# A change to a kernel

A Trainium2 kernel in Tile for eight cores. Each change is traced through the code before it is run; then its result is given, and at the end why.

## The inputs

From the reference program:

~~~python
kernel_name = 'mk_seq_preln_d1_jaxref_r4_629980'
~~~

The reference program's inputs, by name, type and shape, before any split over the cores:

~~~text
L0_attn_hidden_states: bfloat16 [4, 1024, 512]
L0_attn_q_w: bfloat16 [512, 512]
L0_attn_q_b: bfloat16 [512]
L0_attn_k_w: bfloat16 [512, 512]
L0_attn_k_b: bfloat16 [512]
L0_attn_v_w: bfloat16 [512, 512]
L0_attn_v_b: bfloat16 [512]
L0_attn_o_w: bfloat16 [512, 512]
L0_attn_o_b: bfloat16 [512]
L0_ffn_gating_w: bfloat16 [512, 8]
L0_ffn_w1: bfloat16 [8, 512, 2048]
L0_ffn_b1: bfloat16 [8, 2048]
L0_ffn_w2: bfloat16 [8, 2048, 512]
L0_ffn_b2: bfloat16 [8, 512]
~~~

## The kernel

This version passes the check below. Parts that the changes do not touch are left out, as marked.

~~~python
import concourse.bass as bass
import concourse.tile as tile
from concourse import mybir
from concourse.libnrt import PhysicalAddress
from concourse.masks import make_identity
from concourse.replica_groups import logical_to_physical_core_id
BF = mybir.dt.bfloat16
F32 = mybir.dt.float32
I32 = mybir.dt.int32
U32 = mybir.dt.uint32
ALU = mybir.AluOpType
ACT = mybir.ActivationFunctionType
AX = mybir.AxisListType
P = 128
NC = 8
ALL = [list(range(8))]
CAP = 1280
NT = CAP // P
ROUNDS = [(0, 512), (512, 896), (896, 1152), (1152, 1280)]
LAST = ROUNDS[3][0]
ENG = mybir.EngineType
def input_shard_spec():
    core = ("core_a", "core_b", "hbm")
    return {
        "L0_attn_hidden_states": (("core_a", "core_b"), "hbm", None),
        "L0_ffn_w1": (core, None, None),
        "L0_ffn_b1": (core, None),
        "L0_ffn_w2": (core, None, None),
        "L0_ffn_b2": (core, None),
    }
def _peer(arm, r):
    return logical_to_physical_core_id(arm.logical - arm.logical % NC + r, arm.node_id_4)
def kernel(tc, ins, outs):
# ... lines 34 to 37 left out
    with ExitStack() as ctx:
        sb = ctx.enter_context(tc.sbuf_pool(name="sb", bufs=1))
# ... lines 40 to 42 left out
        at = at_cm.__enter__()
        ps = ctx.enter_context(tc.psum_pool(name="ps", bufs=6))
        ps2 = ctx.enter_context(tc.psum_pool(name="ps2", bufs=2))
        pid_v = nc.vector.partition_id()
        ctx.enter_context(tc.manual_schedule(engines={ENG.PE, ENG.DVE, ENG.Activation}))
        fin_all = sb.tile([P, 4, 8, 512], BF, name="fin_all")
        x_sb = at.tile([P, 4, 512], BF, name="x_sb")
        nc.sync.dma_start(out=x_sb[:], in_=x_in[0].rearrange("(i p) d -> p i d", p=P))
        kb1 = at.tile([2, 512], BF, name="kb1")
        nc.vector.memset(kb1[:], 1.0)
        wnat = {}
        wn_all = at.tile([P, 4, 4, 512], BF, name="wn_all")
        def load_w(n):
            wnat[n] = wn_all[:, len(wnat)]
            nc.sync.dma_start(
                out=wnat[n], in_=ins[f"L0_attn_{n}_w"][:, :].rearrange("(o p) d -> p o d", p=P))
# ... lines 59 to 61 left out
        vb = at.tile([P, 512], BF, name="vb")
        nc.sync.dma_start(out=vb[:], in_=ins["L0_attn_v_b"][:].unsqueeze(0).broadcast_to([P, 512]))
        load_w("q")
        qb_bf = sb.tile([P, 4], BF, name="qb_bf")
        nc.sync.dma_start(out=qb_bf[:], in_=ins["L0_attn_q_b"][:].rearrange("(m p) -> p m", p=P))
        gw = sb.tile([P, 4, 8], BF, name="gw")
        nc.sync.dma_start(out=gw[:], in_=ins["L0_ffn_gating_w"][:, :].rearrange("(c p) e -> p c e", p=P))
        ob_bf = sb.tile([P, 4], BF, name="ob_bf")
        nc.sync.dma_start(out=ob_bf[:], in_=ins["L0_attn_o_b"][:].rearrange("(m p) -> p m", p=P))
        load_w("o")
        obrow = at.tile([1, 512], BF, name="obrow")
        nc.sync.dma_start(out=obrow[:], in_=ins["L0_attn_o_b"][:].unsqueeze(0))
        b1_bf = sb.tile([P, 16], BF, name="b1_bf")
        nc.sync.dma_start(out=b1_bf[:], in_=ins["L0_ffn_b1"][0].rearrange("(m p) -> p m", p=P))
        b2_bf = sb.tile([P, 512], BF, name="b2_bf")
        nc.sync.dma_start(out=b2_bf[:], in_=ins["L0_ffn_b2"][:, :].broadcast_to([P, 512]))
        w1 = sb.tile([P, 4, 2048], BF, name="w1")
        nc.sync.dma_start(out=w1[:], in_=ins["L0_ffn_w1"][0].rearrange("(c p) h -> p c h", p=P))
        w2 = sb.tile([P, 16, 512], BF, name="w2")
        ones = sb.tile([P, P], BF, name="ones")
        nc.vector.memset(ones[:], 1.0)
        neghalf = sb.tile([P, 4], F32, name="neghalf")
        nc.vector.memset(neghalf[:], -0.5)
        ident = sb.tile([P, P], BF, name="ident")
        make_identity(nc, ident[:])
        eps6 = sb.tile([P, 1], F32, name="eps6")
        nc.vector.memset(eps6[:], 1e-6)
        neg1 = sb.tile([P, 1], F32, name="neg1")
        nc.vector.memset(neg1[:], -1.0)
        warm = ps2.tile([P, P], F32, name="warm", tag="s")
        for _ in range(28):
            nc.tensor.matmul(warm[:], lhsT=ones[:], rhs=ones[:], start=True, stop=True)
        warm_a = wk.tile([P, 4], F32, name="warm_a")
        nc.scalar.activation(out=warm_a[:], in_=neghalf[:], func=ACT.Exp)
        vaug = at.tile([P, 4, 16, 33], BF, name="vaug")
        nc.vector.memset(vaug[:, :, :, 32:33], 1.0)
        bd = at.tile([P, 4, P], BF, name="bd")
        nc.vector.memset(bd[:], 0.0)
        bdz = at.tile([P, 4, P], BF, name="bdz")
        nc.vector.memset(bdz[:], 0.0)
        ecnt = [0]
        def evac(out_ap, in_ap):
            ecnt[0] += 1
            if ecnt[0] % 2:
                nc.scalar.copy(out=out_ap, in_=in_ap)
            else:
                nc.vector.tensor_copy(out=out_ap, in_=in_ap)
        wT = {}
        def w_transpose(n, engines):
            wT[n] = at.tile([P, 4, 512], BF, name="wT_" + n)
            for c in range(4):
                pt = ps.tile([P, 4, P], BF, name="pt", tag="mm")
                for o in range(4):
                    nc.tensor.transpose(pt[:, o, :], wnat[n][:, o, c * P:(c + 1) * P], ident[:])
                if engines[c] == "a":
                    nc.scalar.copy(out=wT[n][:, c, :], in_=pt[:].rearrange("p a b -> p (a b)"))
                else:
                    nc.vector.tensor_copy(out=wT[n][:, c, :], in_=pt[:].rearrange("p a b -> p (a b)"))
        xrT = at.tile([P, 4, 512], BF, name="xrT")
        xnT = at.tile([P, 4, 512], BF, name="xnT")
        xns = [at.tile([P, 512], BF, name=f"xn{i}") for i in range(4)]
        mv1 = sb.tile([P, 4, 2], F32, name="mv1")
        ve1 = sb.tile([P, 4], F32, name="ve1")
        rs1 = sb.tile([P, 4], F32, name="rs1")
        def st1(i):
            st = wk.tile([P, 6], F32, name="ln_st")
            nc.vector.bn_stats(out=st[:], in_=x_sb[:, i, :])
            nc.vector.bn_aggr(out=mv1[:, i, :], in_=st[:])
        def rstd(rs, ve, mv, i, n):
            nc.vector.tensor_scalar(out=ve[:, i:i + n], in0=mv[:, i:i + n, 1], scalar1=1e-5, scalar2=None, op0=ALU.add)
            nc.gpsimd.tensor_tensor(out=rs[:, i:i + n], in0=ve[:, i:i + n], in1=neghalf[:, 0:n], op=ALU.pow)
        def xn1(i):
            nc.vector.tensor_scalar(out=xns[i][:], in0=x_sb[:, i, :], scalar1=mv1[:, i, 0:1], scalar2=rs1[:, i:i + 1],
                                    op0=ALU.subtract, op1=ALU.mult)
        def xt(i, src, dst, e):
            pt = ps.tile([P, 4, P], BF, name="pt", tag="mm")
            for c in range(4):
                nc.tensor.transpose(pt[:, c, :], src[:, c * P:(c + 1) * P], ident[:])
            if e == "a":
                nc.scalar.copy(out=dst[:, :, i * P:(i + 1) * P], in_=pt[:])
            else:
                nc.vector.tensor_copy(out=dst[:, :, i * P:(i + 1) * P], in_=pt[:])
        for i in range(4):
            xt(i, x_sb[:, i, :], xrT, "a")
        st1(0); rstd(rs1, ve1, mv1, 0, 1); st1(1); rstd(rs1, ve1, mv1, 1, 1)
        xn1(0)
        w_transpose("k", "adad")
        xn1(1); st1(2); rstd(rs1, ve1, mv1, 2, 1); xt(0, xns[0], xnT, "a"); st1(3); rstd(rs1, ve1, mv1, 3, 1)
        xt(1, xns[1], xnT, "a"); xn1(2); xn1(3)
        upper = sb.tile([P, P], BF, name="upper")
        nc.gpsimd.affine_select(out=upper[:], in_=ones[:], pattern=[[1, P]], compare_op=ALU.is_gt,
                                fill=0.0, base=0, channel_multiplier=-1)
        iota_i = sb.tile([P, P], I32, name="iota_i")
        nc.gpsimd.iota(iota_i[:], pattern=[[1, P]], base=0, channel_multiplier=0)
        iota8 = sb.tile([P, 4, 8], F32, name="iota8")
        nc.gpsimd.tensor_copy(out=iota8[:], in_=iota_i[:, 0:8].unsqueeze(1).broadcast_to([P, 4, 8]))
        notfirst = sb.tile([P, 8, 32], F32, name="notfirst")
        nc.gpsimd.memset(notfirst[:], 1.0)
        nc.gpsimd.memset(notfirst[:, :, 0:1], 0.0)
        iota_s = sb.tile([32, CAP], F32, name="iota_s")
        sval = sb.tile([P, NT], F32, name="sval")
        kw = dict(allow_small_or_imprecise_dtypes=True)
        for n0, n1 in ROUNDS[:3]:
            nt = (n1 - n0) // P
            nc.gpsimd.iota(iota_s[:, n0:n1], pattern=[[1, nt], [nt, P]], base=n0, channel_multiplier=0, **kw)
            nc.gpsimd.iota(sval[:, n0 // P:n1 // P], pattern=[[1, nt]], base=n0, channel_multiplier=nt, **kw)
        nc.gpsimd.iota(iota_s[:, LAST:], pattern=[[1, 2], [2, 64]], base=LAST, channel_multiplier=0, **kw)
        for h in range(2):
            nc.gpsimd.iota(sval[64 * h:64 * h + 64, NT - 1:], pattern=[[0, 1]], base=LAST + h, channel_multiplier=2, **kw)
        smax = sb.tile([P, 8], F32, name="smax")
        for g in range(4):
            nc.gpsimd.memset(smax[:, 2 * g:2 * g + 2], float(ROUNDS[g][1] - 1))
        tab = sb.tile([32, 132], BF, name="tab")
        ti = sb.tile([32, 2], I32, name="ti")
        nc.gpsimd.iota(ti[:, 0:1], pattern=[[0, 1]], base=0, channel_multiplier=1)
        qb = sb.tile([P, 4], F32, name="qb")
        nc.gpsimd.tensor_copy(out=qb[:], in_=qb_bf[:])
        qb1 = sb.tile([P, 4], F32, name="qb1")
        nc.gpsimd.tensor_scalar(out=qb1[:], in0=qb[:], scalar1=1.0, scalar2=None, op0=ALU.add)
        b1 = sb.tile([P, 16], F32, name="b1")
        nc.gpsimd.tensor_copy(out=b1[:], in_=b1_bf[:])
        W1s = sb.tile([32, 8, 32], BF, name="W1s")
        own_e = sb.tile([32, 4], BF, name="own_e")
        def consts():
            nc.vector.tensor_scalar(out=ti[:, 1:2], in0=ti[:, 0:1], scalar1=3, scalar2=None, op0=ALU.bitwise_and)
            nc.gpsimd.tensor_copy(out=tab[:, 129:130], in_=ti[:, 1:2])
            nc.vector.tensor_tensor(out=ti[:, 0:1], in0=ti[:, 0:1], in1=ti[:, 1:2], op=ALU.subtract)
            nc.gpsimd.tensor_scalar(out=tab[:, 128:129], in0=ti[:, 0:1], scalar1=128.0, scalar2=None, op0=ALU.mult)
            nc.gpsimd.memset(W1s[:], 0.0)
            nc.vector.tensor_copy(out=own_e[:].unsqueeze(2),
                                  in_=ident[0:32, 0:32].rearrange("k (i e) -> k i e", e=8)[:, :, bass.ds(pid_v, 1)])
            for c in range(8):
                nc.gpsimd.tensor_copy(out=W1s[:, c, 4 * c:4 * c + 4], in_=own_e[:])
        kp = at.tile([P, 4, 512], BF, name="kp", tag="kp")
        obb = at.tile([P, 4, P], BF, name="obb")
        nc.gpsimd.tensor_copy(out=obb[:], in_=ob_bf[:].unsqueeze(2).broadcast_to([P, 4, P]))
        for i in range(4):
            pk = ps.tile([P, 512], F32, name="pk", tag="mm")
            for c in range(4):
                nc.tensor.matmul(pk[:], lhsT=xnT[:, c, i * P:(i + 1) * P], rhs=wT["k"][:, c, :],
                                 start=(c == 0), stop=False)
            nc.tensor.matmul(pk[:], lhsT=ones[0:2, :], rhs=kb1[:], start=False, stop=True)
            e = wk.tile([P, 512], BF, name="elu_e")
            nc.scalar.activation(out=e[:], in_=pk[:], func=ACT.Exp, bias=neg1[:])
            nc.vector.scalar_tensor_tensor(out=kp[:, i, :], in0=e[:], scalar=1.0, in1=pk[:], op0=ALU.min, op1=ALU.max)
            if i == 0:
                w_transpose("v", "aada")
                xt(2, xns[2], xnT, "a"); xt(3, xns[3], xnT, "d")
            if i == 1:
                consts()
            pv = ps.tile([P, 512], F32, name="pv", tag="mm")
            for c in range(4):
                nc.tensor.matmul(pv[:], lhsT=xnT[:, c, i * P:(i + 1) * P], rhs=wT["v"][:, c, :],
                                 start=(c == 0), stop=(c == 3))
            nc.vector.tensor_tensor(out=vaug[:, i, :, 0:32], in0=pv[:].rearrange("p (h e) -> p h e", h=16),
                                    in1=vb[:].rearrange("p (h e) -> p h e", h=16), op=ALU.add)
        w_transpose("q", "adad")
        kv = at.tile([32, 16 * 33], BF, name="kv")
        for g in range(2):
            pkv = ps2.tile([32, 8, 33], F32, name="pkv", tag="s")
            for h in range(8):
                hh = g * 8 + h
                for i in range(4):
                    nc.tensor.matmul(pkv[:, h, :], lhsT=kp[:, i, hh * 32:(hh + 1) * 32], rhs=vaug[:, i, hh, :],
                                     start=(i == 0), stop=(i == 3))
            nc.vector.tensor_copy(out=kv[:, g * 264:(g + 1) * 264], in_=pkv[:].rearrange("p a b -> p (a b)"))
        kv_all = at.tile([32, 8, 16 * 33], BF, name="kv_all")
        with tc.collective(replica_groups=ALL, shared_outs=[kv_all[:]], sems=1) as cc:
            inc = cc.remote_dma_broadcast_einops(kv_all[:], kv[:], remote_sem=cc.sems[0], repeat="R p f -> S p R f")
            cc.wait_inc(cc.sems[0], inc, acquire=[kv_all[:]])
        pgs = ps2.tile([P, 8], F32, name="pgs", tag="s")
        for c in range(4):
            nc.tensor.matmul(pgs[:], lhsT=ones[:], rhs=gw[:, c, :], start=(c == 0), stop=(c == 3))
        gmean = at.tile([P, 8], F32, name="gmean")
        nc.vector.tensor_scalar(out=gmean[:], in0=pgs[:], scalar1=1.0 / 512, scalar2=None, op0=ALU.mult)
        gwf = at.tile([P, 4, 8], F32, name="gwf")
        nc.vector.tensor_tensor(out=gwf[:], in0=gw[:], in1=gmean[:].unsqueeze(1).broadcast_to([P, 4, 8]), op=ALU.subtract)
        gwc = [at.tile([P, 4, 8], BF, name=f"gwc{j}") for j in range(2)]
        nc.vector.tensor_copy(out=gwc[0][:], in_=gwf[:])
        nc.vector.tensor_tensor(out=gwc[1][:], in0=gwf[:], in1=gwc[0][:], op=ALU.subtract)
        qpT = at.tile([P, 4, 512], BF, name="qpT")
        for m in range(4):
            pq = ps.tile([P, 512], F32, name="pq", tag="mm")
            for c in range(4):
                nc.tensor.matmul(pq[:], lhsT=wT["q"][:, c, m * P:(m + 1) * P], rhs=xnT[:, c, :],
                                 start=(c == 0), stop=(c == 3))
            e = wk.tile([P, 512], BF, name="elu_e")
            nc.scalar.activation(out=e[:], in_=pq[:], func=ACT.Exp, bias=qb[:, m:m + 1])
            e1 = wk.tile([P, 512], BF, name="elu_r")
            nc.vector.tensor_scalar(out=e1[:], in0=e[:], scalar1=1.0, scalar2=None, op0=ALU.min)
            nc.vector.scalar_tensor_tensor(out=qpT[:, m, :], in0=pq[:], scalar=qb1[:, m:m + 1], in1=e1[:],
                                           op0=ALU.add, op1=ALU.max)
        nc.scalar.dma_start(out=w2[:], in_=ins["L0_ffn_w2"][0].rearrange("(c p) d -> p c d", p=P))
        w_transpose("o", "adad")
        pwg = ps2.tile([P, 4, 8], F32, name="pwg", tag="s")
        for c in range(4):
            for j in range(2):
                for o in range(4):
                    nc.tensor.matmul(pwg[:, c, :], lhsT=wnat["o"][:, o, c * P:(c + 1) * P], rhs=gwc[j][:, o, :],
                                     start=(j == 0 and o == 0), stop=(j == 1 and o == 3))
        wgs = [at.tile([P, 4, 8], BF, name=f"wg{j}") for j in range(2)]
        nc.vector.tensor_copy(out=wgs[0][:], in_=pwg[:])
        nc.vector.tensor_tensor(out=wgs[1][:], in0=pwg[:], in1=wgs[0][:], op=ALU.subtract)
        plx = ps2.tile([P, 5, 8], F32, name="plx", tag="s")
        for i in range(5):
            for j in range(2):
                for c in range(4):
                    nc.tensor.matmul(plx[:, i, :], lhsT=obb[:, c, :] if i == 4 else xrT[:, c, i * P:(i + 1) * P],
                                     rhs=gwc[j][:, c, :], start=(j == 0 and c == 0), stop=(j == 1 and c == 3))
        lgx = at.tile([P, 5, 8], F32, name="lgx")
        nc.vector.tensor_copy(out=lgx[:], in_=plx[:])
        nc.vector.tensor_tensor(out=lgx[:, 0:4], in0=lgx[:, 0:4], in1=lgx[:, 4:5].broadcast_to([P, 4, 8]), op=ALU.add)
        kvs = at.tile([32, 4, 4, 33], F32, name="kvs")
        pair = pid_v // 2
        kv_pair = kv_all[:].rearrange("p (a b) f -> p a b f", b=2)
        nc.vector.tensor_tensor(out=kvs[:].rearrange("p a b c -> p (a b c)").unsqueeze(1),
                                in0=kv_pair[:, bass.ds(pair, 1), 0, :],
                                in1=kv_pair[:, bass.ds(pair, 1), 1, :], op=ALU.add)
        for r in range(4):
            nc.vector.tensor_copy(out=bd[32 * r:32 * r + 32, :, 32 * r:32 * r + 32], in_=kvs[:, :, r, 0:32])
            nc.scalar.copy(out=bdz[32 * r:32 * r + 32, :, 32 * r:32 * r + 32],
                           in_=kvs[:, :, r, 32:33].broadcast_to([32, 4, 32]))
        aT = at.tile([P, 4, 512], BF, name="aT", tag="kp")
        xnb = at.tile([P, 4, 512], BF, name="xnb")
        pk = sb.tile([P, 4, 262], I32, name="pk")
        mv2 = sb.tile([P, 4, 2], F32, name="mv2")
        rs2 = sb.tile([P, 4], F32, name="rs2")
        ve2 = sb.tile([P, 4], F32, name="ve2")
        zs = at.tile([P, 2, 512], F32, name="zs", tag="wT_k")
        mx = sb.tile([P, 4, 8], F32, name="mx")
        mi = sb.tile([P, 4, 8], U32, name="mi")
        nm = sb.tile([P, 4], F32, name="nm")
        nmr = sb.tile([P, 4], F32, name="nmr")
        Xall = nc.dram_tensor("Xall", [8, P, 4, 512], BF)
        nz = [ps.tile([P, 512], F32, name=f"nz{j}", tag="mm") for j in range(2)]
        nz += [ps2.tile([P, 512], F32, name=f"nz{j}", tag="s") for j in (2, 3)]
        def heads(m):
            pn, pz = nz[2 * (m % 2)], nz[2 * (m % 2) + 1]
            nc.tensor.matmul(pz[:], lhsT=bdz[:, m, :], rhs=qpT[:, m, :], start=True, stop=True)
            nc.tensor.matmul(pn[:], lhsT=bd[:, m, :], rhs=qpT[:, m, :], start=True, stop=True)
            zz = zs[:, m % 2, :]
            nc.scalar.activation(out=zz, in_=pz[:], func=ACT.Identity, bias=eps6[:])
            nc.vector.reciprocal(out=zz, in_=zz)
            nc.vector.tensor_tensor(out=aT[:, m, :], in0=pn[:], in1=zz, op=ALU.mult)
        heads(0); heads(1)
        po_t = [ps.tile([P, 512], F32, name="po", tag="mm") for i in range(4)]
        for i in range(4):
            nc.tensor.matmul(po_t[i][:], lhsT=ones[0:1, :], rhs=obrow[:], start=True, stop=False)
            nc.tensor.matmul(po_t[i][:], lhsT=ident[:], rhs=x_sb[:, i, :], start=False, stop=False)
        def oproj(m):
            for i in range(4):
                nc.tensor.matmul(po_t[i][:], lhsT=aT[:, m, i * P:(i + 1) * P], rhs=wT["o"][:, m, :],
                                 start=False, stop=(m == 3))
        def stat2(i):
            st = wk.tile([P, 6], F32, name="ln_st")
            nc.vector.bn_stats(out=st[:], in_=po_t[i][:])
            nc.vector.bn_aggr(out=mv2[:, i, :], in_=st[:])
        def rs_2(i):
            nc.vector.tensor_scalar(out=nm[:, i:i + 2], in0=mv2[:, i:i + 2, 0], scalar1=-1.0, scalar2=None, op0=ALU.mult)
            rstd(rs2, ve2, mv2, i, 2)
            nc.gpsimd.tensor_tensor(out=nmr[:, i:i + 2], in0=nm[:, i:i + 2], in1=rs2[:, i:i + 2], op=ALU.mult)
        def xn2(i):
            nc.scalar.activation(out=xnb[:, i, :], in_=po_t[i][:], func=ACT.Identity, scale=rs2[:, i:i + 1],
                                 bias=nmr[:, i:i + 1])
        def s6(i):
            nc.scalar.copy(out=pk[:].bitcast(BF)[:, i, 0:512], in_=po_t[i][:])
        oproj(0); heads(2); oproj(1); heads(3); oproj(2); oproj(3)
        plg = ps2.tile([P, 4, 8], F32, name="plg", tag="s")
        for i in range(4):
            for j in range(2):
                for c in range(4):
                    nc.tensor.matmul(plg[:, i, :], lhsT=aT[:, c, i * P:(i + 1) * P], rhs=wgs[j][:, c, :],
                                     start=(j == 0 and c == 0), stop=(j == 1 and c == 3))
        stat2(0); stat2(1); rs_2(0); xn2(0); xn2(1)
        lg = sb.tile([P, 4, 8], F32, name="lg")
        nc.vector.tensor_tensor(out=lg[:], in0=plg[:], in1=lgx[:, 0:4], op=ALU.add)
        for i in range(4):
            nc.vector.max(out=mx[:, i, :], in_=lg[:, i, :])
        for i in range(4):
            nc.vector.max_index(out=mi[:, i, :], in_max=mx[:, i, :], in_values=lg[:, i, :])
        mif = sb.tile([P, 4, 2], F32, name="mif")
        nc.vector.tensor_copy(out=mif[:], in_=mi[:, :, 0:2])
        ohb = sb.tile([P, 2, 4, 8], F32, name="ohb")
        nc.vector.tensor_tensor(out=ohb[:], in0=iota8[:].unsqueeze(1).broadcast_to([P, 2, 4, 8]),
                                in1=mif[:].rearrange("p i k -> p k i").unsqueeze(3).broadcast_to([P, 2, 4, 8]), op=ALU.is_equal)
        oh = [ohb[:, 0], ohb[:, 1]]
        sel = sb.tile([P, 32], BF, name="sel")
        nc.vector.tensor_tensor(out=sel[:].rearrange("p (i e) -> p i e", i=4), in0=oh[0], in1=oh[1], op=ALU.add)
        pst = ps2.tile([32, P], BF, name="pst", tag="s")
        nc.tensor.transpose(pst[:], sel[:], ident[:])
        cumT = sb.tile([32, P], BF, name="cumT")
        nc.vector.tensor_tensor_scan(out=cumT[:], data0=ones[0:32, :], data1=pst[:], initial=0.0, op0=ALU.mult, op1=ALU.add)
        cum_all = sb.tile([32, 8, P], BF, name="cum_all")
        stat2(2); stat2(3); rs_2(2); xn2(2); xn2(3)
        md = sb.tile([P, 4, 8], F32, name="md")
        nc.vector.tensor_tensor(out=md[:], in0=mx[:], in1=mx[:, :, 0:1].broadcast_to([P, 4, 8]), op=ALU.subtract)
        nc.vector.tensor_tensor(out=md[:], in0=md[:], in1=rs2[:].unsqueeze(2).broadcast_to([P, 4, 8]), op=ALU.mult)
        W2s = sb.tile([32, 8, 32], BF, name="W2s")
        nc.vector.tensor_tensor_scan(out=W2s[:].rearrange("p a b -> p (a b)"),
                                     data0=notfirst[0:32].rearrange("p a b -> p (a b)"),
                                     data1=W1s[:].rearrange("p a b -> p (a b)"), initial=0.0, op0=ALU.mult, op1=ALU.add)
        nc.vector.tensor_tensor(out=W2s[:], in0=W2s[:], in1=W1s[:], op=ALU.subtract)
        for i in range(4):
            s6(i)
        ex = sb.tile([P, 4, 8], F32, name="ex")
        nc.scalar.activation(out=ex[:], in_=md[:], func=ACT.Exp)
        ssum = sb.tile([P, 4], F32, name="ssum")
        nc.vector.tensor_reduce(out=ssum[:], in_=ex[:], axis=AX.X, op=ALU.add)
        rsum = sb.tile([P, 4], F32, name="rsum")
        nc.vector.reciprocal(out=rsum[:], in_=ssum[:])
        g = sb.tile([P, 4, 2], F32, name="g")
        nc.vector.tensor_tensor(out=g[:], in0=ex[:, :, 0:2], in1=rsum[:].unsqueeze(2).broadcast_to([P, 4, 2]), op=ALU.mult)
        gs = sb.tile([P, 4], F32, name="gs")
        nc.vector.tensor_reduce(out=gs[:], in_=g[:], axis=AX.X, op=ALU.add)
        nc.vector.tensor_scalar(out=gs[:], in0=gs[:], scalar1=1e-8, scalar2=None, op0=ALU.add)
        gr = sb.tile([P, 4], F32, name="gr")
        nc.vector.reciprocal(out=gr[:], in_=gs[:])
        wgt = sb.tile([P, 4, 2], F32, name="wgt")
# ... lines 380 to 391 left out
        pbase = ps2.tile([32, 1], F32, name="pbase", tag="s")
        for c in range(8):
            nc.tensor.matmul(pbase[:], lhsT=W2s[:, c, :], rhs=cum_all[:, c, 127:128], start=(c == 0), stop=(c == 7))
        ptab = ps2.tile([32, 128], F32, name="ptab", tag="s")
        for c in range(8):
            nc.tensor.matmul(ptab[:], lhsT=W1s[:, c, :], rhs=cum_all[:, c, :], start=(c == 0), stop=(c == 7))
        bT = sb.tile([32, 1], F32, name="bT")
        nc.vector.tensor_copy(out=bT[:], in_=pbase[:])
        bTi = sb.tile([32, 2], I32, name="bTi")
        nc.vector.tensor_copy(out=bTi[:, 0:1], in_=pbase[:])
        nc.scalar.copy(out=tab[:, 0:128], in_=ptab[:])
        eT = sb.tile([32, 1], F32, name="eT")
# ... lines 404 to 407 left out
        ohT = sb.tile([32, CAP], BF, name="ohT")
        geT = sb.tile([32, CAP], BF, name="geT")
        grow = sb.tile([P, NT], I32, name="grow")
        IG = ((0, 1), (1, 4), (4, 7), (7, 10))
        pxs = {}
        def idx1(q):
            t0, t1 = IG[q]
            cs = slice(t0 * P, t1 * P)
            nc.vector.tensor_scalar(out=geT[:, cs], in0=iota_s[:, cs], scalar1=bT[:], scalar2=None, op0=ALU.is_ge)
            nc.vector.scalar_tensor_tensor(out=ohT[:, cs], in0=iota_s[:, cs], scalar=eT[:], in1=geT[:, cs],
                                           op0=ALU.is_lt, op1=ALU.mult)
            px = ps.tile([P, 3, 132], F32, name="px", tag="mm")
            for t in range(t0, t1):
                nc.tensor.matmul(px[:, t - t0, :], lhsT=ohT[:, t * P:(t + 1) * P], rhs=tab[:], start=True, stop=True)
            pxs[q] = px
        def idx2(q):
# ... lines 424 to 426 left out
            rr = wk.tile([P, 3], F32, name="rr")
            nc.vector.tensor_reduce(out=rr[:, 0:n], in_=px[:, 0:n, 130:132], axis=AX.X, op=ALU.add)
            f = wk.tile([P, 3], F32, name="fr")
            nc.vector.tensor_reduce(out=f[:, 0:n], in_=px[:, 0:n, 128:130], axis=AX.X, op=ALU.add)
            nc.vector.tensor_tensor(out=rr[:, 0:n], in0=sval[:, t0:t1], in1=rr[:, 0:n], op=ALU.subtract)
            cn = wk.tile([P, 3], F32, name="cn")
            for j in range(n):
                junk = wk.tile([P, P], BF, name="junk")
# ... lines 435 to 438 left out
        def keep_warm(n):
            pw = ps.tile([P, 512], F32, name="pw", tag="mm")
            for _ in range(n):
                nc.tensor.matmul(pw[:, 0:P], lhsT=ones[:], rhs=ones[:], start=True, stop=True)
# ... lines 443 to 448 left out
        for T in range(NT):
            xg = ff.tile([P, 512], BF, name=f"xg{T}")
# ... lines 451 to 453 left out
        xT = ff.tile([P, 4, CAP], BF, name="xT")
        hT = ff.tile([P, 16, CAP], BF, name="hT")
        y = ff.tile([P, NT, 512], BF, name="y")
        X1all = nc.dram_tensor("X1all", [8, P, 4, 262], I32)
        Y = nc.dram_tensor("Yall", [8, CAP, 512], BF)
        Yr = Y[:, :, :].rearrange("r s d -> (r s) d")
        YA = [Y[:, n0:n1, :].rearrange("r (p t) d -> r p (t d)", p=P) for n0, n1 in ROUNDS[:3]]
        YB = Y[:, LAST:CAP, :].rearrange("r (q h) d -> r q (h d)", h=2)
        of = out[:, :, :].rearrange("b s d -> (b s) d").rearrange("(g j p) d -> p g j d", p=P, j=8)
        pc = ff.tile([P, 4, 2, 260], I32, name="pc")
        rowc = sb.tile([P, 4, 2, 2], I32, name="rowc")
        wc = sb.tile([P, 4, 2, 2], F32, name="wc")
        ylast = ff.tile([64, 2, 512], BF, name="ylast")
        pid_s = nc.sync.partition_id()
        def tr(T):
            pt = ps.tile([P, 4, P], BF, name="pt", tag="mm")
            for d in range(4):
                nc.tensor.transpose(pt[:, d, :], xgs[T][:, d * P:(d + 1) * P], ident[:])
            evac(xT[:, :, T * P:(T + 1) * P], pt[:])
        def ffn1(n0, n1, only=""):
            n = n1 - n0
            for hc in range(16):
                ph = ps.tile([P, 512], F32, name="ph", tag="mm")
                for d in range(4):
                    nc.tensor.matmul(ph[:, 0:n], lhsT=w1[:, d, hc * P:(hc + 1) * P], rhs=xT[:, d, n0:n1],
                                     start=(d == 0), stop=(d == 3))
                if hc % 2 or only == "a":
                    nc.scalar.activation(out=hT[:, hc, n0:n1], in_=ph[:, 0:n], func=ACT.Relu, bias=b1[:, hc:hc + 1])
                else:
                    nc.vector.tensor_scalar(out=hT[:, hc, n0:n1], in0=ph[:, 0:n], scalar1=b1[:, hc:hc + 1], scalar2=0.0,
                                            op0=ALU.add, op1=ALU.max)
        def ffn2(t):
            py = ps.tile([P, 512], F32, name="py", tag="mm")
            if t == NT - 1:
                nc.tensor.matmul(py[:], lhsT=ones[0:1, :], rhs=b2_bf[0:1, :], start=True, stop=False)
            for hc in range(16):
                nc.tensor.matmul(py[:], lhsT=hT[:, hc, t * P:(t + 1) * P], rhs=w2[:, hc, :],
                                 start=(hc == 0 and t < NT - 1), stop=(hc == 15))
            if t < NT - 1:
                nc.vector.tensor_tensor(out=y[:, t, :], in0=py[:], in1=b2_bf[:], op=ALU.add)
            else:
                nc.vector.tensor_copy(out=ylast[:, 0, :], in_=py[0:64, :])
                nc.scalar.copy(out=ylast[:, 1, :], in_=py[64:128, :])
        for g in range(4):
            for j in range(0, 8, 2):
                nc.gpsimd.memset(fin_all[:, g, j:j + 2], 0.0)
        dmask = sb.tile([32, 8, 8, 4], BF, name="dmask")
        nc.vector.tensor_tensor(
            out=dmask[:],
            in0=ident[0:32, 0:32].rearrange("k (i e) -> k e i", e=8).unsqueeze(2).broadcast_to([32, 8, 8, 4]),
            in1=cum_all[:, :, 127:128].rearrange("k c o -> k o c").unsqueeze(3).broadcast_to([32, 8, 8, 4]), op=ALU.mult)
        tr(0); ffn1(0, P, "a")
        ptot = ps2.tile([P, 256], F32, name="ptot", tag="s")
        nc.tensor.matmul(ptot[:], lhsT=ones[0:32, :], rhs=dmask[:].rearrange("k e c i -> k (e c i)"), start=True, stop=True)
        cum = sb.tile([P, 8, 32], F32, name="cum")
        nc.vector.tensor_tensor_scan(out=cum[:].rearrange("p a b -> p (a b)"), data0=notfirst[:].rearrange("p a b -> p (a b)"),
                                     data1=ptot[:], initial=0.0, op0=ALU.mult, op1=ALU.add)
        base = sb.tile([P, 8, 32], F32, name="base")
        nc.vector.tensor_tensor(out=base[:].rearrange("p a b -> p (a b)"), in0=cum[:].rearrange("p a b -> p (a b)"),
                                in1=ptot[:], op=ALU.subtract)
        ppos = ps2.tile([P, 32], F32, name="ppos", tag="s")
        nc.tensor.matmul(ppos[:], lhsT=upper[:], rhs=sel[:], start=True, stop=True)
        slo = sb.tile([P, 4, 8], F32, name="slo")
        nc.vector.tensor_copy(out=slo[:], in_=base[:, :, bass.ds(pid_v * 4, 4)].rearrange("p e i -> p i e"))
        nc.vector.tensor_tensor(out=slo[:], in0=slo[:], in1=ppos[:].rearrange("p (i e) -> p i e", e=8), op=ALU.add)
        slot = sb.tile([P, 4, 2], F32, name="slot")
        for k in range(2):
            tmp = sb.tile([P, 4, 8], F32, name=f"sltmp{k}")
            nc.vector.tensor_tensor(out=tmp[:], in0=slo[:], in1=oh[k], op=ALU.mult)
            nc.vector.tensor_reduce(out=slot[:, :, k], in_=tmp[:], axis=AX.X, op=ALU.add)
        valid = sb.tile([P, 4, 2], F32, name="valid")
        nc.vector.tensor_scalar(out=valid[:], in0=slot[:], scalar1=float(CAP), scalar2=None, op0=ALU.is_lt)
        nc.vector.tensor_tensor(out=wgt[:], in0=wgt[:], in1=valid[:], op=ALU.mult)
        scap = sb.tile([P, 1], F32, name="scap")
        nc.vector.tensor_copy(out=scap[:], in_=smax[:, bass.ds(pid_v, 1)])
        for cap, c0 in ((scap[:], 256), (float(CAP - 1), 260)):
            sm = sb.tile([P, 4, 2], F32, name=f"sm{c0}")
# ... lines 531 to 533 left out
        late = sb.tile([P, 3, 8], F32, name="late")
# ... lines 535 to 537 left out
        flag = sb.tile([P, 1], F32, name="flag")
        nc.vector.tensor_reduce(out=flag[:], in_=late[:].rearrange("p g e -> p (g e)"), axis=AX.X, op=ALU.add)
        flag_i = sb.tile([P, 1], I32, name="flag_i")
        nc.vector.tensor_copy(out=flag_i[:], in_=flag[:])
        nc.vector.tensor_copy(out=pk[:].bitcast(F32)[:, :, 258:260], in_=wgt[:])
        with tc.collective(replica_groups=ALL, shared_outs=[X1all[:, :, :, :], Y[:, :, :], fin_all[:]], sems=10) as cc:
            def send_y(g):
                t0, t1 = ROUNDS[g][0] // P, ROUNDS[g][1] // P
                if g < 3:
                    cc.remote_dma_broadcast_einops(YA[g],
                                                   y[:, t0:t1, :].rearrange("p t d -> p (t d)"),
                                                   remote_sem=cc.sems[1 + g], repeat="R p f -> S R p f",
                                                   local_sem=cc.sems[9])
                else:
                    cc.remote_dma_broadcast_einops(YB, ylast[:].rearrange("p t d -> p (t d)"),
                                                   remote_sem=cc.sems[1 + g], repeat="R p f -> S R p f",
                                                   local_sem=cc.sems[9])
            def wait_y(g):
                t0, t1 = ROUNDS[g][0] // P, ROUNDS[g][1] // P
                cc.wait_inc(cc.sems[1 + g], 16, acquire=[YA[g] if g < 3 else YB])
            gts, fins = {}, {}
            def unpack():
                nc.gpsimd.tensor_copy(out=rowc[:], in_=pc[:, :, :, 256:258])
                nc.gpsimd.tensor_copy(out=wc[:], in_=pc[:].bitcast(F32)[:, :, :, 258:260])
            def gather(g, which=((0, 0), (0, 1), (1, 0), (1, 1))):
                for i, k in which:
                    gk = gp.tile([P, 512], BF, name=f"gk{i}{k}", bufs=1)
                    nc.gpsimd.indirect_dma_start(out=gk[:], out_offset=None, in_=Yr,
                                                 in_offset=bass.IndirectOffsetOnAxis(ap=rowc[:, g, i, k:k + 1], axis=0))
                    gts[g, i, k] = gk
            def combine(g, rows=(0, 1)):
                if 0 in rows:
                    fins[g] = gp.tile([P, 2, 512], BF, name="fin", bufs=2)
                fin = fins[g]
                for i in rows:
                    acc = gp.tile([P, 512], F32, name="acc", bufs=2)
                    nc.vector.scalar_tensor_tensor(out=acc[:], in0=gts[g, i, 0][:], scalar=wc[:, g, i, 0:1],
                                                   in1=pc[:].bitcast(BF)[:, g, i, 0:512], op0=ALU.mult, op1=ALU.add)
                    nc.vector.scalar_tensor_tensor(out=fin[:, i, :], in0=gts[g, i, 1][:], scalar=wc[:, g, i, 1:2], in1=acc[:],
                                                   op0=ALU.mult, op1=ALU.add)
            def send_fin(g):
                fin = fins[g]
                for arm in tc.SwitchCoreId([ENG.Pool], n=128):
                    me = arm.logical % NC
                    if me < 4:
                        pa = PhysicalAddress.from_phys(_peer(arm, 0), node_id=arm.node_id_4)
                        cc.remote_dma(fin_all[:, g, 2 * me:2 * me + 2, :], fin[:], remote_sem=cc.sems[5 + g],
                                      pid=pa.pnc, routing_id=pa.rid, dma_engine_mask=0xFFFF)
                    if me == 0:
                        cc.wait_inc(cc.sems[5 + g], 64, acquire=[fin_all[:, g]])
            def store(g):
                for j in range(8):
                    nc.sync.dma_start(out=of[:, g, j, :], in_=fin_all[:, g, j])
# ... lines 591 to 626 left out
            store(2); store(3)
            cc.wait_inc(cc.sems[9], 4 * nc.gpsimd.remote_dma_broadcast_local_sem_inc,
                        acquire_for_writing=[y[:], ylast[:]], block_collective=True)
        with tc.If(nc.values_load(flag_i[0:1, 0:1], engines=[ENG.Pool, ENG.DVE, ENG.SP], min_val=0, max_val=24) != 0):
            for t in range(32):
                pf = gp.tile([P, 262], I32, name="pf", bufs=1)
                nc.sync.dma_start(out=pf[:], in_=X1all[t // 4, :, t % 4, :])
                rf = gp.tile([P, 2], I32, name="rf", bufs=2)
                nc.gpsimd.tensor_copy(out=rf[:], in_=pf[:, 260:262])
                gt = []
                for k in range(2):
                    gk = gp.tile([P, 512], BF, name=f"gk{t % 2}{k}", bufs=1)
# ... lines 639 to 641 left out
                acc = gp.tile([P, 512], F32, name="acc", bufs=2)
                nc.vector.scalar_tensor_tensor(out=acc[:], in0=gt[0][:], scalar=pf[:].bitcast(F32)[:, 258:259],
                                               in1=pf[:].bitcast(BF)[:, 0:512], op0=ALU.mult, op1=ALU.add)
                fin = gp.tile([P, 512], BF, name="finf", bufs=1)
# ... lines 646 to 649 left out
~~~

## The check

Each version is built for the chip and then run in the instruction-level simulator with its race detector on. The run must end, and the outputs must be finite and agree with the reference within bounds. A version can fail by a data race, a semaphore race, a deadlock, NaN or inf, wrong values, a read of memory that it has not written, or a refusal by the build. The simulator fills memory that was never written with NaN and refuses most reads of bytes that still belong to an earlier tile. Tile gives a tile its slot at its first write; tiles of one tag take their slots in the order in which the code first writes them, while other ready work may be reordered; a deadlock over slots is found when the kernel is built. The race detector takes semaphore waits and drains, with what follows from them, as order. Queue order serves between TensorE's matmuls and transposes, except in the row-tile case below; on another engine it does not order a compute instruction's write after an earlier compute instruction's read, whatever the distance. It also counts as data races, when nothing orders them, two engines on one PSUM bank and 32-partition quadrant, reads included; two matmuls from different row tiles of one tiling mode into one bank and quadrant; and two Pool instructions in which different Q7 cores both read or both write the same 16 partitions, the cores being counted from each operand's start partition. A wait on an engine's compute instruction covers its earlier compute instructions. Most reads of SBUF or PSUM bytes last written under another tensor's name are refused, padding included.

## Change 1, to the kernel above

~~~diff
--- before.py
+++ after.py
@@ -84,8 +84,6 @@
         nc.vector.memset(neghalf[:], -0.5)
         ident = sb.tile([P, P], BF, name="ident")
         make_identity(nc, ident[:])
-        eps6 = sb.tile([P, 1], F32, name="eps6")
-        nc.vector.memset(eps6[:], 1e-6)
         neg1 = sb.tile([P, 1], F32, name="neg1")
         nc.vector.memset(neg1[:], -1.0)
         warm = ps2.tile([P, P], F32, name="warm", tag="s")
@@ -97,8 +95,8 @@
         nc.vector.memset(vaug[:, :, :, 32:33], 1.0)
         bd = at.tile([P, 4, P], BF, name="bd")
         nc.vector.memset(bd[:], 0.0)
-        bdz = at.tile([P, 4, P], BF, name="bdz")
-        nc.vector.memset(bdz[:], 0.0)
+        bdk = at.tile([P, 64], BF, name="bdk")
+        nc.vector.memset(bdk[:], 0.0)
         ecnt = [0]
         def evac(out_ap, in_ap):
             ecnt[0] += 1
@@ -117,6 +115,8 @@
                     nc.scalar.copy(out=wT[n][:, c, :], in_=pt[:].rearrange("p a b -> p (a b)"))
                 else:
                     nc.vector.tensor_copy(out=wT[n][:, c, :], in_=pt[:].rearrange("p a b -> p (a b)"))
+        pool_order = tc.manual_schedule(engines={ENG.Pool})
+        pool_order.__enter__()
         xrT = at.tile([P, 4, 512], BF, name="xrT")
         xnT = at.tile([P, 4, 512], BF, name="xnT")
         xns = [at.tile([P, 512], BF, name=f"xn{i}") for i in range(4)]
@@ -141,13 +141,12 @@
                 nc.scalar.copy(out=dst[:, :, i * P:(i + 1) * P], in_=pt[:])
             else:
                 nc.vector.tensor_copy(out=dst[:, :, i * P:(i + 1) * P], in_=pt[:])
-        for i in range(4):
-            xt(i, x_sb[:, i, :], xrT, "a")
+        xt(0, x_sb[:, 0, :], xrT, "a"); xt(1, x_sb[:, 1, :], xrT, "a")
         st1(0); rstd(rs1, ve1, mv1, 0, 1); st1(1); rstd(rs1, ve1, mv1, 1, 1)
-        xn1(0)
-        w_transpose("k", "adad")
-        xn1(1); st1(2); rstd(rs1, ve1, mv1, 2, 1); xt(0, xns[0], xnT, "a"); st1(3); rstd(rs1, ve1, mv1, 3, 1)
-        xt(1, xns[1], xnT, "a"); xn1(2); xn1(3)
+        w_transpose("k", "aaaa")
+        xn1(0); st1(2); rstd(rs1, ve1, mv1, 2, 1); xn1(1)
+        xt(0, xns[0], xnT, "d"); xt(1, xns[1], xnT, "a")
+        st1(3); rstd(rs1, ve1, mv1, 3, 1); xn1(2); xn1(3)
         upper = sb.tile([P, P], BF, name="upper")
         nc.gpsimd.affine_select(out=upper[:], in_=ones[:], pattern=[[1, P]], compare_op=ALU.is_gt,
                                 fill=0.0, base=0, channel_multiplier=-1)
@@ -182,6 +181,13 @@
         nc.gpsimd.tensor_copy(out=b1[:], in_=b1_bf[:])
         W1s = sb.tile([32, 8, 32], BF, name="W1s")
         own_e = sb.tile([32, 4], BF, name="own_e")
+        selh = at.tile([32, 4, P], BF, name="selh")
+        obb = at.tile([P, 4, P], BF, name="obb")
+        nc.gpsimd.tensor_copy(out=obb[:], in_=ob_bf[:].unsqueeze(2).broadcast_to([P, 4, P]))
+        def clear_fin(g):
+            for j in range(0, 8, 2):
+                nc.gpsimd.memset(fin_all[:, g, j:j + 2], 0.0)
+        clear_fin(0); clear_fin(1)
         def consts():
             nc.vector.tensor_scalar(out=ti[:, 1:2], in0=ti[:, 0:1], scalar1=3, scalar2=None, op0=ALU.bitwise_and)
             nc.gpsimd.tensor_copy(out=tab[:, 129:130], in_=ti[:, 1:2])
@@ -193,8 +199,6 @@
             for c in range(8):
                 nc.gpsimd.tensor_copy(out=W1s[:, c, 4 * c:4 * c + 4], in_=own_e[:])
         kp = at.tile([P, 4, 512], BF, name="kp", tag="kp")
-        obb = at.tile([P, 4, P], BF, name="obb")
-        nc.gpsimd.tensor_copy(out=obb[:], in_=ob_bf[:].unsqueeze(2).broadcast_to([P, 4, P]))
         for i in range(4):
             pk = ps.tile([P, 512], F32, name="pk", tag="mm")
             for c in range(4):
@@ -206,9 +210,15 @@
             nc.vector.scalar_tensor_tensor(out=kp[:, i, :], in0=e[:], scalar=1.0, in1=pk[:], op0=ALU.min, op1=ALU.max)
             if i == 0:
                 w_transpose("v", "aada")
-                xt(2, xns[2], xnT, "a"); xt(3, xns[3], xnT, "d")
+                xt(2, xns[2], xnT, "d"); xt(3, xns[3], xnT, "a")
             if i == 1:
                 consts()
+            if i >= 2:
+                xt(i, x_sb[:, i, :], xrT, "a")
+            if i == 2:
+                nc.vector.tensor_tensor(out=selh[:].rearrange("k m (r e) -> k (m r) e", r=4),
+                                        in0=ident[0:32, 0:16].unsqueeze(2).broadcast_to([32, 16, 32]),
+                                        in1=ident[0:32, 16:32].unsqueeze(2).broadcast_to([32, 16, 32]), op=ALU.add)
             pv = ps.tile([P, 512], F32, name="pv", tag="mm")
             for c in range(4):
                 nc.tensor.matmul(pv[:], lhsT=xnT[:, c, i * P:(i + 1) * P], rhs=wT["v"][:, c, :],
@@ -229,6 +239,7 @@
         with tc.collective(replica_groups=ALL, shared_outs=[kv_all[:]], sems=1) as cc:
             inc = cc.remote_dma_broadcast_einops(kv_all[:], kv[:], remote_sem=cc.sems[0], repeat="R p f -> S p R f")
             cc.wait_inc(cc.sems[0], inc, acquire=[kv_all[:]])
+        clear_fin(2); clear_fin(3)
         pgs = ps2.tile([P, 8], F32, name="pgs", tag="s")
         for c in range(4):
             nc.tensor.matmul(pgs[:], lhsT=ones[:], rhs=gw[:, c, :], start=(c == 0), stop=(c == 3))
@@ -252,7 +263,7 @@
             nc.vector.scalar_tensor_tensor(out=qpT[:, m, :], in0=pq[:], scalar=qb1[:, m:m + 1], in1=e1[:],
                                            op0=ALU.add, op1=ALU.max)
         nc.scalar.dma_start(out=w2[:], in_=ins["L0_ffn_w2"][0].rearrange("(c p) d -> p c d", p=P))
-        w_transpose("o", "adad")
+        w_transpose("o", "aaaa")
         pwg = ps2.tile([P, 4, 8], F32, name="pwg", tag="s")
         for c in range(4):
             for j in range(2):
@@ -260,8 +271,8 @@
                     nc.tensor.matmul(pwg[:, c, :], lhsT=wnat["o"][:, o, c * P:(c + 1) * P], rhs=gwc[j][:, o, :],
                                      start=(j == 0 and o == 0), stop=(j == 1 and o == 3))
         wgs = [at.tile([P, 4, 8], BF, name=f"wg{j}") for j in range(2)]
-        nc.vector.tensor_copy(out=wgs[0][:], in_=pwg[:])
-        nc.vector.tensor_tensor(out=wgs[1][:], in0=pwg[:], in1=wgs[0][:], op=ALU.subtract)
+        wgf = at.tile([P, 4, 8], F32, name="wgf")
+        nc.scalar.copy(out=wgf[:], in_=pwg[:])
         plx = ps2.tile([P, 5, 8], F32, name="plx", tag="s")
         for i in range(5):
             for j in range(2):
@@ -269,8 +280,7 @@
                     nc.tensor.matmul(plx[:, i, :], lhsT=obb[:, c, :] if i == 4 else xrT[:, c, i * P:(i + 1) * P],
                                      rhs=gwc[j][:, c, :], start=(j == 0 and c == 0), stop=(j == 1 and c == 3))
         lgx = at.tile([P, 5, 8], F32, name="lgx")
-        nc.vector.tensor_copy(out=lgx[:], in_=plx[:])
-        nc.vector.tensor_tensor(out=lgx[:, 0:4], in0=lgx[:, 0:4], in1=lgx[:, 4:5].broadcast_to([P, 4, 8]), op=ALU.add)
+        nc.scalar.copy(out=lgx[:], in_=plx[:])
         kvs = at.tile([32, 4, 4, 33], F32, name="kvs")
         pair = pid_v // 2
         kv_pair = kv_all[:].rearrange("p (a b) f -> p a b f", b=2)
@@ -279,35 +289,55 @@
                                 in1=kv_pair[:, bass.ds(pair, 1), 1, :], op=ALU.add)
         for r in range(4):
             nc.vector.tensor_copy(out=bd[32 * r:32 * r + 32, :, 32 * r:32 * r + 32], in_=kvs[:, :, r, 0:32])
-            nc.scalar.copy(out=bdz[32 * r:32 * r + 32, :, 32 * r:32 * r + 32],
-                           in_=kvs[:, :, r, 32:33].broadcast_to([32, 4, 32]))
+            nc.scalar.copy(out=bdk[32 * r:32 * r + 32, r:r + 61:20].unsqueeze(2), in_=kvs[:, :, r, 32:33])
         aT = at.tile([P, 4, 512], BF, name="aT", tag="kp")
         xnb = at.tile([P, 4, 512], BF, name="xnb")
         pk = sb.tile([P, 4, 262], I32, name="pk")
         mv2 = sb.tile([P, 4, 2], F32, name="mv2")
         rs2 = sb.tile([P, 4], F32, name="rs2")
         ve2 = sb.tile([P, 4], F32, name="ve2")
-        zs = at.tile([P, 2, 512], F32, name="zs", tag="wT_k")
         mx = sb.tile([P, 4, 8], F32, name="mx")
         mi = sb.tile([P, 4, 8], U32, name="mi")
         nm = sb.tile([P, 4], F32, name="nm")
         nmr = sb.tile([P, 4], F32, name="nmr")
         Xall = nc.dram_tensor("Xall", [8, P, 4, 512], BF)
         nz = [ps.tile([P, 512], F32, name=f"nz{j}", tag="mm") for j in range(2)]
-        nz += [ps2.tile([P, 512], F32, name=f"nz{j}", tag="s") for j in (2, 3)]
+        def numer(m):
+            nc.tensor.matmul(nz[2 * (m % 2)][:], lhsT=bd[:, m, :], rhs=qpT[:, m, :], start=True, stop=True)
         def heads(m):
             pn, pz = nz[2 * (m % 2)], nz[2 * (m % 2) + 1]
-            nc.tensor.matmul(pz[:], lhsT=bdz[:, m, :], rhs=qpT[:, m, :], start=True, stop=True)
-            nc.tensor.matmul(pn[:], lhsT=bd[:, m, :], rhs=qpT[:, m, :], start=True, stop=True)
-            zz = zs[:, m % 2, :]
-            nc.scalar.activation(out=zz, in_=pz[:], func=ACT.Identity, bias=eps6[:])
-            nc.vector.reciprocal(out=zz, in_=zz)
-            nc.vector.tensor_tensor(out=aT[:, m, :], in0=pn[:], in1=zz, op=ALU.mult)
-        heads(0); heads(1)
+            nc.tensor.matmul(pz[:], lhsT=selh[:, m, :], rhs=rzT[:].rearrange("k i t -> k (i t)"), start=True, stop=True)
+            nc.scalar.copy(out=rzs[:, m % 2, :], in_=pz[:])
+            nc.vector.tensor_tensor(out=aT[:, m, :], in0=pn[:], in1=rzs[:, m % 2, :], op=ALU.mult)
+        rzs = at.tile([P, 2, 512], F32, name="rzs", tag="wT_k")
+        pzn = ps2.tile([P, 4, 16], F32, name="pzn", tag="s")
+        for i in range(4):
+            for m in range(4):
+                nc.tensor.matmul(pzn[:, i, :], lhsT=qpT[:, m, i * P:(i + 1) * P], rhs=bdk[:, 16 * m:16 * m + 16],
+                                 start=(m == 0), stop=(m == 3))
+        zn = at.tile([P, 4, 16], F32, name="zn")
+        nc.vector.tensor_scalar(out=zn[:], in0=pzn[:], scalar1=1e-6, scalar2=None, op0=ALU.add)
+        rz = at.tile([P, 4, 16], F32, name="rz")
+        nc.vector.reciprocal(out=rz[:], in_=zn[:])
+        rzb = at.tile([P, 4, 2, 16], BF, name="rzb")
+        nc.vector.tensor_copy(out=rzb[:, :, 0, :], in_=rz[:])
+        nc.vector.tensor_tensor(out=rzb[:, :, 1, :], in0=rz[:], in1=rzb[:, :, 0, :], op=ALU.subtract)
+        numer(0)
         po_t = [ps.tile([P, 512], F32, name="po", tag="mm") for i in range(4)]
-        for i in range(4):
+        def po_init(i):
             nc.tensor.matmul(po_t[i][:], lhsT=ones[0:1, :], rhs=obrow[:], start=True, stop=False)
             nc.tensor.matmul(po_t[i][:], lhsT=ident[:], rhs=x_sb[:, i, :], start=False, stop=False)
+        po_init(0); po_init(1)
+        prT = ps2.tile([32, 4, P], BF, name="prT", tag="s")
+        for i in range(4):
+            nc.tensor.transpose(prT[:, i, :], rzb[:, i].rearrange("p j h -> p (j h)"), ident[:])
+        rzT = at.tile([32, 4, P], BF, name="rzT")
+        nc.vector.tensor_copy(out=rzT[:], in_=prT[:])
+        nc.vector.tensor_copy(out=wgs[0][:], in_=wgf[:])
+        nc.vector.tensor_tensor(out=wgs[1][:], in0=wgf[:], in1=wgs[0][:], op=ALU.subtract)
+        nc.vector.tensor_tensor(out=lgx[:, 0:4], in0=lgx[:, 0:4], in1=lgx[:, 4:5].broadcast_to([P, 4, 8]), op=ALU.add)
+        nz += [ps2.tile([P, 512], F32, name=f"nz{j}", tag="s") for j in (2, 3)]
+        heads(0); numer(1); heads(1); po_init(2); po_init(3)
         def oproj(m):
             for i in range(4):
                 nc.tensor.matmul(po_t[i][:], lhsT=aT[:, m, i * P:(i + 1) * P], rhs=wT["o"][:, m, :],
@@ -325,7 +355,7 @@
                                  bias=nmr[:, i:i + 1])
         def s6(i):
             nc.scalar.copy(out=pk[:].bitcast(BF)[:, i, 0:512], in_=po_t[i][:])
-        oproj(0); heads(2); oproj(1); heads(3); oproj(2); oproj(3)
+        oproj(0); numer(2); heads(2); oproj(1); numer(3); heads(3); oproj(2); oproj(3)
         plg = ps2.tile([P, 4, 8], F32, name="plg", tag="s")
         for i in range(4):
             for j in range(2):
@@ -333,6 +363,7 @@
                     nc.tensor.matmul(plg[:, i, :], lhsT=aT[:, c, i * P:(i + 1) * P], rhs=wgs[j][:, c, :],
                                      start=(j == 0 and c == 0), stop=(j == 1 and c == 3))
         stat2(0); stat2(1); rs_2(0); xn2(0); xn2(1)
+        pool_order.__exit__(None, None, None)
         lg = sb.tile([P, 4, 8], F32, name="lg")
         nc.vector.tensor_tensor(out=lg[:], in0=plg[:], in1=lgx[:, 0:4], op=ALU.add)
         for i in range(4):
@@ -494,9 +525,6 @@
             else:
                 nc.vector.tensor_copy(out=ylast[:, 0, :], in_=py[0:64, :])
                 nc.scalar.copy(out=ylast[:, 1, :], in_=py[64:128, :])
-        for g in range(4):
-            for j in range(0, 8, 2):
-                nc.gpsimd.memset(fin_all[:, g, j:j + 2], 0.0)
         dmask = sb.tile([32, 8, 8, 4], BF, name="dmask")
         nc.vector.tensor_tensor(
             out=dmask[:],
~~~

### Trace

1. The diff, hunk by hunk.
 - `eps6` and `bdz` go; `bdk` [128,64] BF arrives, zeroed on DVE.
 - A nested `tc.manual_schedule(engines={ENG.Pool})` opens before `xrT` and closes before `lg`.
 - LN1 start: raw `xt` for blocks 0 and 1 only, `w_transpose("k","aaaa")`, reordered `xn1`/`xt`.
 - `selh` [32,4,128] BF is new; `obb` moves up; `clear_fin(g)` replaces the later `fin_all` memsets (0,1 early; 2,3 after the kv collective).
 - K/V loop: engine letters of `xt(2)`/`xt(3)` swap; raw `xt(2)`, `xt(3)` and the `selh` build are added.
 - `w_transpose("o","aaaa")`; `wgf` and `lgx` are copied out of PSUM by ACT; `wgs` and the `lgx` add move later on DVE.
 - `bdk` replaces the `bdz` fill; `zs` becomes `rzs` (tag `wT_k`); `pzn`, `zn`, `rz`, `rzb`, `prT`, `rzT` are new; `numer`, `po_init` split out; `nz2`, `nz3` are created later.

2. `bdk` indices. The write is `bdk[32*r:32*r+32, r:r+61:20].unsqueeze(2)` from `kvs[:, :, r, 32:33]`. For r=0 the columns are 0,20,40,60; for r=3 they are 3,23,43,63, and the end 64 is in bounds. Both sides are [32,4,1]. Block m (`16*m:16*m+16`) holds column 20m+r, which is 4m+r inside the block, so head 4m+r. Partition 32r+e matches `qpT[:, m, :]`, where feature 128m+32r+e belongs to that head. Other entries are zero from the DVE memset under the same name. Each m adds only into its own four columns, and the four matmuls sum to all 16 heads.

3. `pzn` groups. It is [128,4,16] F32, 256 B in one bank. Does `start=(m == 0)` for i=1 destroy i=0? The Trainium skill's PSUM page says `first_mm` clears bits over the bank, not data, and each group has finished all four m before the next starts. i=0 columns 0–15 and i=3 columns 48–63 are never revisited. Closed.

4. The reciprocal path. `zn` = `pzn`+1e-6, the bias that `eps6` supplied. `rzb[:, :, 0, :]` is the BF high part and `rzb[:, :, 1, :]` the residue. The transpose of `rzb[:, i]` seen as [128,32] writes `prT[:, i, :]`, [32,128], BF in and BF out, 1024 B in one bank. Each innermost run is 128 elements, even and word-aligned, so the 2-byte transpose's pairing does no harm. `rzT` row k is 16j+h.

5. `selh`. As (m r)=h, its value is ident[k,h]+ident[k,16+h]: 1 at k=h and k=16+h, else 0. The merge of m (step 128) and r (step 32, count 4) is regular, giving [32,16,32] on all three operands. Matmul `selh[:, m, :]` against `rzT` as [32,512] gives, at output partition 32r+e, high plus low of head 4m+r. That is 1/z to about 16 bits in an fp32 sum, before `aT` is rounded to BF anyway. Values hold; a changed top-2 from so small an error is unlikely.
 Both DVE inputs of the build start at partition 0. `ident` is made earlier, and PE has already read it.

6. Row tiles. `pz` is a K=32 matmul from partitions 0–31, so row tile 0. Only such matmuls write `nz1` and `nz3` during their lives, and earlier tenants are released through their readers. No second row tile appears in these banks. Closed.

7. Tag `mm`, six slots. First writes run `numer(0)`→nz0, `po_init(0)`, `po_init(1)`→po0, po1, `heads(0)`→nz1, then po2, po3. Six live tiles exactly, with no seventh before `oproj(3)` is read. The four slots besides the first ones come from `pt` of `w_transpose("o")`, freed by ACT copies that precede everything ACT does for `heads`. No cycle.

8. Tag `s`, two slots A and B. pgs A, pwg B, plx A (after `gmean`), pzn B (after the `wgf` copy), prT A (after the `lgx` copy), nz2 B (after `zn`), nz3 A (after `rzT`). Was this rotation blocked by the deferred `wgs` work? No: ACT copies `pwg` into `wgf` and `plx` into `lgx` at once, so the slots do not wait for the late DVE lines. `plg` then takes a slot after nz2/nz3's last readers in `heads(3)`.

9. Engine orders from `pzn` on.
 PE: pzn, numer(0), po_init(0,1), prT, pz0, numer(1), pz1, po_init(2,3), oproj(0).
 ACT: wT copies, wgf, lgx, four bdk fills, rzs copies.
 DVE: kvs, four bd fills, zn, rz, rzb twice, rzT, wgs twice, lgx add, aT0, aT1.
 pzn needs bdk and qpT; prT needs rzb; pz0 needs rzT; aT0 needs nz0 and rzs. Each points backwards. Middle trip: `numer(2)` rewrites nz0 after aT0 read it, and `heads(2)` rewrites nz1 and `rzs[:,0,:]` after their readers; Tile tracks these write-after-read pairs. Last trip m=3 is the same on nz2/nz3. Same-bank accesses by two engines are ordered too.

10. Early section. DVE `xn1(0)` needs `rs1` from Pool, which needs only `ve1[:,0]`, an earlier DVE line, and `neghalf`. PE's `xt(0)` comes after the six raw and wT_k transposes, whose `pt` slots ACT frees unaided. `xns[2]`, `xns[3]` are written before loop trip i=0 transposes them. Raw `xt(2)`, `xt(3)` fill `xrT[:, :, 256:512]` in trips 2 and 3, before `plx` reads them. All four blocks are covered.

11. Pool in program order: pows, constants, obb, clear_fin(0,1), `consts`, the kv broadcast and its wait, clear_fin(2,3), then `rs_2`. Could the blocking wait sit ahead of something the kv data needs? `kv` comes from `kp` and `vaug`, whose Pool inputs (`rs1`) are first in the queue. `consts` needs DVE's `ti` and `own_e`, queued before the `kv` copies without depending on the collective. No cycle on a core or between cores. Whether nested manual scheduling has extra builder rules cannot be told from the printed lines.

12. `fin_all`. All 4×4 memsets remain: g 0–3, j pairs 0,2,4,6. They precede the collective that lists `fin_all[:]` in `shared_outs`, so peers write after the clear. Nothing writes it between. Every memset starts at partition 0, so the Q7 core split is equal.

13. Operands and space. Pool additions touch only SBUF; DVE's `aT` has one PSUM input, `pn`. PSUM copies go to SBUF by ACT. `rzs` is 4096 B in the `wT_k` slot, whose tile was 4×512×2 = 4096 B. Net growth of `at` is about 2 KiB; the total cannot be formed because some pools are left out. `eps6`, `bdz`, `zs` have no remaining use in printed lines.

14. Forecast. No fault was found. The riskiest access is `prT`/`nz3` sharing slot A with `plx`; `nc.scalar.copy(out=lgx[:], in_=plx[:])` and the `rzT` copy release it in order. Residual risk lies in the nested Pool schedule. The version should pass.

Verdict before the run: it passes the check (chance of passing: 80 in 100).

### Result

The version passed the check.

## Why change 1 passed

A near version deadlocked:

~~~text
concourse.bass_interp.DeadlockException: Deadlock detected!
Tile pzn_736 (needed by I-737, InstMatmult from kernel.py::313) is waiting for a slot of tag 's' of pool 'ps2' (bufs=2); all of that tag's slots are held by plx_671, pwg_636.
If the tiles on a line above must be live at the same time, raise bufs= for their tag or give some of them another tag.
Core 0, ins I-738, InstMatmult from kernel.py::313 deadlocked waiting for instruction I-737, InstMatmult from kernel.py::313 to start in instruction I-738
Core 0, ins I-739, InstMatmult from kernel.py::313 deadlocked waiting for instruction I-738, InstMatmult from kernel.py::313 to start in instruction I-739
[cut]
~~~

From that version to this one:

~~~diff
--- before.py
+++ after.py
@@ -272,4 +272,6 @@
                                      start=(j == 0 and o == 0), stop=(j == 1 and o == 3))
         wgs = [at.tile([P, 4, 8], BF, name=f"wg{j}") for j in range(2)]
+        wgf = at.tile([P, 4, 8], F32, name="wgf")
+        nc.scalar.copy(out=wgf[:], in_=pwg[:])
         plx = ps2.tile([P, 5, 8], F32, name="plx", tag="s")
         for i in range(5):
@@ -279,4 +281,5 @@
                                      rhs=gwc[j][:, c, :], start=(j == 0 and c == 0), stop=(j == 1 and c == 3))
         lgx = at.tile([P, 5, 8], F32, name="lgx")
+        nc.scalar.copy(out=lgx[:], in_=plx[:])
         kvs = at.tile([32, 4, 4, 33], F32, name="kvs")
         pair = pid_v // 2
@@ -331,7 +334,6 @@
         rzT = at.tile([32, 4, P], BF, name="rzT")
         nc.vector.tensor_copy(out=rzT[:], in_=prT[:])
-        nc.vector.tensor_copy(out=wgs[0][:], in_=pwg[:])
-        nc.vector.tensor_tensor(out=wgs[1][:], in0=pwg[:], in1=wgs[0][:], op=ALU.subtract)
-        nc.vector.tensor_copy(out=lgx[:], in_=plx[:])
+        nc.vector.tensor_copy(out=wgs[0][:], in_=wgf[:])
+        nc.vector.tensor_tensor(out=wgs[1][:], in0=wgf[:], in1=wgs[0][:], op=ALU.subtract)
         nc.vector.tensor_tensor(out=lgx[:, 0:4], in0=lgx[:, 0:4], in1=lgx[:, 4:5].broadcast_to([P, 4, 8]), op=ALU.add)
         nz += [ps2.tile([P, 512], F32, name=f"nz{j}", tag="s") for j in (2, 3)]
~~~

The riskiest place is tag `s` of `ps2`, with two slots. `pgs`, `pwg`, `plx`, `pzn`, `prT`, `nz2`, `nz3` take them in turn, so `pzn` needs the slot of `pwg` and `prT` that of `plx`. A slot comes free only after its tile's last reader.

In the near version those readers were DVE lines placed after `rzT`: `wgs[0]`, `wgs[1]` from `pwg`, and `lgx` from `plx`. DVE runs in written order under `manual_schedule`, and `nc.vector.tensor_scalar(out=zn[:], in0=pzn[:], ...)` stands ahead of them. So `pzn` waited for `pwg`'s release, that release for DVE to pass `zn`, and `zn` for `pzn`. The message names this: `pzn_736` waits, slots "held by plx_671, pwg_636".

Here `nc.scalar.copy(out=wgf[:], in_=pwg[:])` and `nc.scalar.copy(out=lgx[:], in_=plx[:])` are the only readers of the two tiles. They stand on ACT before the `bdk` fills and need nothing from `pzn`. The late DVE lines read SBUF, so they hold no PSUM slot.

The deciding rule, a slot being held until its tile's last reader in a fixed engine order, comes from the code and the message. The near version ends at build, so nothing reaches a chip.

The trace in hindsight. The forecast was right, and step 8 decided it: ACT copies both tiles out, "so the slots do not wait for the late DVE lines"; step 9's engine orders support it.

Step 11 is false where it speaks of "the blocking wait" in the Pool queue: that `cc.wait_inc` has no `block_collective=True`, so it executes nothing and holds no engine; later uses of `kv_all` wait. Its finding of no cycle stands. Step 13's "PSUM copies go to SBUF by ACT" is too broad: DVE copies `prT` into `rzT`, as step 9 lists, which is legal and changes nothing in the forecast.

The counts hold on recount: six `mm` tiles live (`nz0`, `nz1`, four `po`), `rzs` 4096 B like `wT_k`, `bdk` end 64.

The pass settles step 11's doubt about the nested schedule for this build, and step 13's unformed space total, which rested on left-out pools.

To carry over. When PSUM evacuations are moved later on an engine kept in program order, check that no instruction ahead of them on that engine needs a tile that must take the slot they release.
